# Ordering of the hu and hw buffers across the gated product and router weighting of the last two tiles in a hand-synchronised Flamingo block

A Trainium2 kernel in raw Bass, reviewed for correctness before it was run.

## The reference

~~~python
import numpy as np
import jax
import jax.numpy as jnp
def _softmax(x, axis=-1):
    return jax.nn.softmax(x, axis=axis)
def _gelu(x):
    return jax.nn.gelu(x, approximate=True)
def _silu(x):
    return jax.nn.silu(x)
def _sigmoid(x):
    return jax.nn.sigmoid(x)
def _layernorm(x, axis=-1, eps=1e-05):
    m = jnp.mean(x, axis=axis, keepdims=True)
    v = jnp.var(x, axis=axis, keepdims=True)
    return (x - m) / jnp.sqrt(v + eps)
def _scatter_add(tgt, idx, src, axis=0):
    return tgt.at[idx].add(src)
def _segment_sum(src, seg, n):
    return jax.ops.segment_sum(src, seg, n)
kernel_name = 'mk_flamingo_gated_d1_seqx_r8_e16fd3'
def setup_inputs(seed: int=0):
    np.random.seed(seed)
    _w = jnp.asarray
    def _rec_inputs():
        import jax
        import jax.numpy as jnp
        _rk = jax.random.key(seed)
        x = -0.0002928 + 1 * jax.random.normal(jax.random.fold_in(_rk, 1), (32, 64, 128), jnp.float32)
        _lenS = 64 - jax.random.randint(jax.random.fold_in(_rk, 7), (32,), 0, max(1, 64 // 4) + 1, jnp.int32)
        _lenS2 = 64 - jax.random.randint(jax.random.fold_in(_rk, 8), (32,), 0, max(1, 64 // 4) + 1, jnp.int32)
        _ctx_1024P = jax.random.normal(jax.random.fold_in(_rk, 11), (32, 16, 128), jnp.float32)
        _ctx_1024c = jax.random.dirichlet(jax.random.fold_in(_rk, 511), 0.3 * jnp.ones((16,), jnp.float32), (32, 64))
        _ctx_1024t = jnp.einsum('bsk,bkd->bsd', _ctx_1024c, _ctx_1024P)
        _ctx_1024t = _ctx_1024t * jax.lax.rsqrt(jnp.mean(jnp.square(_ctx_1024t)) + 1e-12) * 0.953939
        ctx_1024 = 2.81802e-05 + 1.00001 * (_ctx_1024t + 0.3 * jax.random.normal(jax.random.fold_in(_rk, 611), (32, 64, 128), jnp.float32))
        _g = jax.random.normal(jax.random.fold_in(_rk, 9001), (2, 1), jnp.float32)
        _g = jnp.sign(_g) * jnp.maximum(jnp.abs(_g), 1.0) + (_g == 0) * 1.0
        g_xattn = _g[0]
        g_ffn = _g[1]
        return (x, ctx_1024, g_xattn, g_ffn)
    x, ctx_1024, g_xattn, g_ffn = _rec_inputs()
    def _L0_xattn_setup():
        import jax, jax.numpy as jnp
        import numpy as np
        D_MODEL = 128
        N_HEADS = 16
        HEAD_DIM = D_MODEL // N_HEADS
        key = jax.random.key(seed)
        k1, k2, k3, k4, k5, k6 = jax.random.split(key, 6)
        B, T_q, T_kv = (4, 128, 512)
        s = 1.0 / np.sqrt(D_MODEL)
        return {'query': jax.random.normal(k1, (B, T_q, D_MODEL), dtype=jnp.float32), 'kv_source': jax.random.normal(k2, (B, T_kv, D_MODEL), dtype=jnp.float32), 'w_q': jax.random.normal(k3, (D_MODEL, D_MODEL), dtype=jnp.float32) * s, 'w_k': jax.random.normal(k4, (D_MODEL, D_MODEL), dtype=jnp.float32) * s, 'w_v': jax.random.normal(k5, (D_MODEL, D_MODEL), dtype=jnp.float32) * s, 'w_o': jax.random.normal(k6, (D_MODEL, D_MODEL), dtype=jnp.float32) * s}
    _L0_xattn_all = _L0_xattn_setup()
    _L0_xattn_in = {k: v for k, v in _L0_xattn_all.items() if k in ('w_q', 'w_k', 'w_v', 'w_o')}
    del _L0_xattn_all
    def _L0_ffn_setup():
        import jax, jax.numpy as jnp
        import numpy as np
        B, S, D = (2, 128, 128)
        E, K, F, FS = (8, 2, 64, 128)
        key = jax.random.key(seed)
        ks = jax.random.split(key, 9)
        s = lambda k, shape, fan: jax.random.normal(k, shape, jnp.float32) * fan ** (-0.5)
        return {'x': jax.random.normal(ks[0], (B, S, D), jnp.float32), 'Wr': s(ks[1], (D, E), D), 'Wg': s(ks[2], (E, D, F), D), 'Wu': s(ks[3], (E, D, F), D), 'Wd': s(ks[4], (E, F, D), F), 'Sg': s(ks[5], (D, FS), D), 'Su': s(ks[6], (D, FS), D), 'Sd': s(ks[7], (FS, D), FS), 'expert_bias': jnp.zeros((E,), jnp.float32)}
    _L0_ffn_all = _L0_ffn_setup()
    _L0_ffn_in = {k: v for k, v in _L0_ffn_all.items() if k in ('Wr', 'Wg', 'Wu', 'Wd', 'Sg', 'Su', 'Sd', 'expert_bias')}
    del _L0_ffn_all
    return {'x': x, 'ctx_1024': ctx_1024, 'g_xattn': g_xattn, 'g_ffn': g_ffn, 'L0_xattn_w_q': _L0_xattn_in['w_q'], 'L0_xattn_w_k': _L0_xattn_in['w_k'], 'L0_xattn_w_v': _L0_xattn_in['w_v'], 'L0_xattn_w_o': _L0_xattn_in['w_o'], 'L0_ffn_Wr': _L0_ffn_in['Wr'], 'L0_ffn_Wg': _L0_ffn_in['Wg'], 'L0_ffn_Wu': _L0_ffn_in['Wu'], 'L0_ffn_Wd': _L0_ffn_in['Wd'], 'L0_ffn_Sg': _L0_ffn_in['Sg'], 'L0_ffn_Su': _L0_ffn_in['Su'], 'L0_ffn_Sd': _L0_ffn_in['Sd'], 'L0_ffn_expert_bias': _L0_ffn_in['expert_bias']}
def reference(x, ctx_1024, g_xattn, g_ffn, L0_xattn_w_q, L0_xattn_w_k, L0_xattn_w_v, L0_xattn_w_o, L0_ffn_Wr, L0_ffn_Wg, L0_ffn_Wu, L0_ffn_Wd, L0_ffn_Sg, L0_ffn_Su, L0_ffn_Sd, L0_ffn_expert_bias):
    import jax
    import jax.numpy as jnp
    def _L0_xattn_ref(query, kv_source, w_q, w_k, w_v, w_o):
        import jax, jax.numpy as jnp
        import numpy as np
        D_MODEL = 128
        N_HEADS = 16
        HEAD_DIM = D_MODEL // N_HEADS
        B, T_q, _ = query.shape
        T_kv = kv_source.shape[1]
        q = (query @ w_q.T).reshape(B, T_q, N_HEADS, HEAD_DIM)
        k = (kv_source @ w_k.T).reshape(B, T_kv, N_HEADS, HEAD_DIM)
        v = (kv_source @ w_v.T).reshape(B, T_kv, N_HEADS, HEAD_DIM)
        scale = HEAD_DIM ** (-0.5)
        attn = jax.nn.softmax(jnp.einsum('bqhd,bkhd->bhqk', q, k) * scale, axis=-1)
        out = jnp.einsum('bhqk,bkhd->bqhd', attn, v).reshape(B, T_q, D_MODEL)
        return out @ w_o.T
    def _L0_ffn_ref(x, Wr, Wg, Wu, Wd, Sg, Su, Sd, expert_bias):
        import jax, jax.numpy as jnp
        import numpy as np
        B, S, D = (2, 128, 128)
        E, K, F, FS = (8, 2, 64, 128)
        b, s, d = x.shape
        xf = x.reshape(-1, d)
        T = xf.shape[0]
        logits = xf @ Wr + expert_bias
        top_v, top_i = jax.lax.top_k(logits, K)
        probs = jax.nn.softmax(top_v, axis=-1)
        rw = jnp.zeros_like(logits).at[jnp.arange(T)[:, None], top_i].set(probs)
        gate = jnp.einsum('td,edf->tef', xf, Wg)
        up = jnp.einsum('td,edf->tef', xf, Wu)
        h = jax.nn.silu(gate) * up
        eo = jnp.einsum('tef,efd->ted', h, Wd)
        out = jnp.einsum('te,ted->td', rw, eo)
        out = out + jax.nn.silu(xf @ Sg) * (xf @ Su) @ Sd
        return out.reshape(b, s, d)
    x = x + jnp.tanh(g_xattn[0]) * _L0_xattn_ref(_layernorm(x, axis=-1), ctx_1024, L0_xattn_w_q, L0_xattn_w_k, L0_xattn_w_v, L0_xattn_w_o)
    x = x + jnp.tanh(g_ffn[0]) * _L0_ffn_ref(_layernorm(x, axis=-1), L0_ffn_Wr, L0_ffn_Wg, L0_ffn_Wu, L0_ffn_Wd, L0_ffn_Sg, L0_ffn_Su, L0_ffn_Sd, L0_ffn_expert_bias)
    return x
_drawn_inputs = setup_inputs
def setup_inputs(seed=0):
    import zlib
    import numpy as np
    out = dict(_drawn_inputs(seed))
    spreads = {'L0_ffn_expert_bias': (0.0, 0.1)}
    factors = {}
    for name, (base, spread) in spreads.items():
        noise = np.random.default_rng([zlib.crc32(name.encode()), seed]).standard_normal(out[name].shape)
        drawn = base * np.exp(spread * noise) if base else spread * noise
        out[name] = jnp.asarray(drawn.astype(out[name].dtype))
    for name, factor in factors.items():
        out[name] = (out[name] * factor).astype(out[name].dtype)
    return out
~~~

## The kernel before

This version failed with a data race:

~~~text
RaceCondition: Single-core race (core 0)
WRITE(hu) without proper synchronization with prior op READ(hu) which is Pool instruction #223, but this WRITE is only synchronized with Pool instructions through #222.
Prior Instruction I-619 :  PL TensorTensor wait:S[hu_ready0]>=15 out=[dt.float32@hw_set:[[640, 128], [1, 384]]] in=[dt.float32@hu_set:[[640, 128], [1, 384]], dt.float32@rw_set:[[10, 128], [1, 6], [0, 64]]] op=AluOpType.mult  update:S[hw_ready0]++1
Current Instruction I-1058 : DVE TensorTensor wait:S[sg_done0]>=16 out=[dt.float32@hu_set:[[640, 128], [1, 384]]] in=[dt.float32@sg_set:[[640, 128], [1, 384]], dt.float32@ps_u_set:[[512, 128], [1, 384]]] op=AluOpType.mult  update:S[hu_ready0]++1
~~~

~~~python
from contextlib import ExitStack
import concourse.bass as bass
from concourse import mybir
F32 = mybir.dt.float32
F32R = mybir.dt.float32r
U32 = mybir.dt.uint32
ALU = mybir.AluOpType
ACT = mybir.ActivationFunctionType
AX = mybir.AxisListType
P = 128
SEQ = 64
SEQS = P // SEQ
HEADS, HD = 16, 8
PAIRS = HEADS // 2
QUADS = 4
SCALE = HD ** -0.5
EPS = 1e-5
EXPERTS, FE, FS = 8, 64, 128
F0 = 6 * FE
F1 = 2 * FE + FS
FALL = F0 + F1
CHUNKS = FALL // P
FILL = {(0, -1): 4, (0, 0): 4, (1, 0): 4, (0, 1): 0, (1, 1): 2, 3: 5, 2: 2}
C_ID, C_MASK, C_IOTA, C_ONES, C_END = 0, 128, 132, 140, 204
A_Q, A_K, A_V, A_O, A_END = 0, 128, 256, 384, 512
E_G0, E_U0, E_R = 0, F0, 2 * F0
E_G1 = E_R + EXPERTS
E_U1 = E_G1 + F1
E_D = E_U1 + F1
E_END = E_D + CHUNKS * P
def block_kernel(nc, x, ctxT, gates, consts, w_attn, w_ffn, expert_bias, out):
    n_tiles = x.shape[0] // P
    x_tiles = x.rearrange("(t p) d -> p t d", p=P)
    out_tiles = out.rearrange("(t p) d -> t p d", p=P)
    last = n_tiles - 1
    with ExitStack() as stack:
        def sbuf(name, shape, dt=F32):
            return stack.enter_context(nc.sbuf_tensor(name, shape, dt))
        def sem(name):
            return stack.enter_context(nc.semaphore(name))
        cst = sbuf("cst", [P, C_END])
        wa = sbuf("wa", [P, A_END])
        we = sbuf("we", [P, E_END])
        we_hi = sbuf("we_hi", [P, E_D], F32R)
        we_lo = sbuf("we_lo", [P, E_D], F32R)
        bias = sbuf("bias", [P, EXPERTS])
        g_in = sbuf("g_in", [P, 2])
        g_tanh = sbuf("g_tanh", [P, 2])
        zeros = sbuf("zeros", [P, P])
        pows = sbuf("pows", [P, 3])
        ident = cst[:, C_ID:C_ID + P]
        head_mask = cst[:, C_MASK:C_MASK + 4]
        iota = cst[:, C_IOTA:C_IOTA + EXPERTS]
        x_all = sbuf("x_all", [P, n_tiles, P])
        ctx = sbuf("ctx", [P, 2, P])
        st1 = sbuf("st1", [P, 6])
        mv1 = sbuf("mv1", [P, 2])
        ve1 = sbuf("ve1", [P, 1])
        rstd1 = sbuf("rstd1", [P, 1])
        xln = sbuf("xln", [P, 2, P])
        xlnT = sbuf("xlnT", [P, P])
        qT = sbuf("qT", [P, 2, P])
        kT = sbuf("kT", [P, P])
        km = sbuf("km", [P, 2, SEQS, 4, SEQ])
        vx = sbuf("vx", [P, 2, SEQS * QUADS, 2, 48])
        row_max = sbuf("row_max", [P, HEADS])
        probs = sbuf("probs", [P, 2, HEADS, SEQ])
        pT = sbuf("pT", [P, PAIRS, P])
        rden = sbuf("rden", [P, P])
        oT = sbuf("oT", [P, P])
        st2 = sbuf("st2", [P, 6])
        mv2 = sbuf("mv2", [P, 2])
        ve2 = sbuf("ve2", [P, 1])
        rstd2 = sbuf("rstd2", [P, 1])
        x2ln = sbuf("x2ln", [P, P])
        x2h = sbuf("x2h", [P, P], F32R)
        x2l = sbuf("x2l", [P, P], F32R)
        logits = sbuf("logits", [P, EXPERTS])
        top = sbuf("top", [P, 8])
        top_at = sbuf("top_at", [P, 8], U32)
        top_atf = sbuf("top_atf", [P, 8])
        e21 = sbuf("e21", [P, 1])
        den2 = sbuf("den2", [P, 1])
        half_p = sbuf("half_p", [P, 2])
        pick = sbuf("pick", [P, 2, EXPERTS])
        rw = sbuf("rw", [P, EXPERTS + FS // FE])
        th = sbuf("th", [P, FALL])
        sg = sbuf("sg", [P, FALL])
        hu = sbuf("hu", [P, FALL])
        hw = sbuf("hw", [P, FALL])
        hT = sbuf("hT", [P, CHUNKS, P])
        def bank(name):
            return stack.enter_context(nc.psum_tensor(name, [P, 512], F32))
        ps_s = stack.enter_context(nc.psum_tensor("ps_s", [P, HEADS, SEQ], F32))
        ps_t = [bank("ps_t0"), bank("ps_t1")]
        ps_g, ps_u, ps_qkv, ps_o = bank("ps_g"), bank("ps_u"), bank("ps_qkv"), bank("ps_o")
        Q, K, V, Y2 = (ps_qkv[:, P * i:P * (i + 1)] for i in range(4))
        O, X2T, Y1 = (ps_o[:, P * i:P * (i + 1)] for i in range(3))
        XT = ps_t[0][:, 3 * P:4 * P]
        D = ps_t[1][:, 0:P]
        consts_in, attn_in, ffn_in, small_in = sem("consts_in"), sem("attn_in"), sem("ffn_in"), sem("small_in")
        x_in = [sem("x_in0"), sem("x_in1"), sem("x_in2")]
        ctx_in = [sem("ctx_in0"), sem("ctx_in1")]
        stored = sem("stored")
        zeros_set = sem("zeros_set")
        we_hi_ready, we_lo_ready = sem("we_hi_ready"), sem("we_lo_ready")
        pows_ready, vx_zeroed, rw_half, gates_ready = sem("pows_ready"), sem("vx_zeroed"), sem("rw_half"), sem("gates_ready")
        st1_done, mv1_ready, rstd1_ready, ve1_done, xln_ready = sem("st1_done"), sem("mv1_ready"), sem("rstd1_ready"), sem("ve1_done"), sem("xln_ready")
        xT_ready, xlnT_ready, qkv_ready = sem("xT_ready"), sem("xlnT_ready"), sem("qkv_ready")
        kT_ready, vx_ready, km_ready = sem("kT_ready"), sem("vx_ready"), sem("km_ready")
        s_half_done, scores_ready = sem("s_half_done"), sem("scores_ready")
        max_done = [sem("max_done0"), sem("max_done1")]
        shifted = [sem("shifted0"), sem("shifted1")]
        probs_ready = [sem("probs_ready0"), sem("probs_ready1")]
        pT_ready = [sem("pT_ready0"), sem("pT_ready1")]
        pT_copied = [sem("pT_copied0"), sem("pT_copied1")]
        den_ready, rden_done, pv_ready, oT_ready, y1_ready = sem("den_ready"), sem("rden_done"), sem("pv_ready"), sem("oT_ready"), sem("y1_ready")
        x1_done, st2_done, mv2_ready, ve2_done, rstd2_ready = sem("x1_done"), sem("st2_done"), sem("mv2_ready"), sem("ve2_done"), sem("rstd2_ready")
        x2ln_ready, x2T_ready, x2h_ready, x2l_ready = sem("x2ln_ready"), sem("x2T_ready"), sem("x2h_ready"), sem("x2l_ready")
        g_ready = [sem("g_ready0"), sem("g_ready1")]
        u_ready = [sem("u_ready0"), sem("u_ready1")]
        th_ready = [sem("th_ready0"), sem("th_ready1")]
        sg_done = [sem("sg_done0"), sem("sg_done1")]
        hu_ready = [sem("hu_ready0"), sem("hu_ready1")]
        hw_ready = [sem("hw_ready0"), sem("hw_ready1")]
        logits_done, top_done, top_ready, e21_ready = sem("logits_done"), sem("top_done"), sem("top_ready"), sem("e21_ready")
        den2_done, p1_done, p2_done = sem("den2_done"), sem("p1_done"), sem("p2_done")
        picked, rw_done = sem("picked"), sem("rw_done")
        hT_ready = [sem("hT_ready0"), sem("hT_ready1")]
        hT_copied = [sem("hT_copied0"), sem("hT_copied1")]
        y2_ready, out_ready = sem("y2_ready"), sem("out_ready")
        block = stack.enter_context(nc.Block())
        def wait(eng, semaphore, value):
            if isinstance(value, int) and value <= 0:
                return
            eng.wait_ge(semaphore, value)
        def wait_apart(eng, semaphore, value, settled):
            if not isinstance(value, int):
                eng.wait_ge(settled, 1)
            wait(eng, semaphore, value)
        def run_steps(eng, step, ending):
            for s in range(-2, 4):
                step(s, s)
            with eng.Fori(4, last - 2, 2) as s:
                step(s, 4)
                step(s + 1, 5)
            for s in range(last - 1, last + 1):
                step(s, s)
            ending()
        def exists(t):
            return 0 <= t <= last
        def tile_of(array, t):
            return array[:, bass.ds(t, 1), :].rearrange("p o d -> p (o d)")
        part = [slice(0, F0), slice(F0, FALL)]
        g_cols = [slice(E_G0, E_G0 + F0), slice(E_G1, E_G1 + F1)]
        u_cols = [slice(E_U0, E_U0 + F0 + EXPERTS), slice(E_U1, E_U1 + F1)]
        width = [F0, F1]
        chunks = [range(F0 // P), range(F0 // P, CHUNKS)]
        s_banks = [ps_s[:, 8 * c:8 * c + 8, :].rearrange("p h k -> p (h k)") for c in range(2)]
        def gu_banks(f, k):
            return s_banks if f == 1 and k == last else (ps_g, ps_u)
        def probs_bank(c, k):
            return s_banks[c] if k == last else ps_t[c][:]
        def den_bank(k):
            return s_banks[0][:, 0:P] if k == last else D
        def v_window(slot, b, pair):
            c = pair % 2
            return vx[:, slot, QUADS * b + pair // 2, :, :].rearrange("p c w -> p (c w)")[:, 32 * c:32 * c + 32]
        loads = [slice(0, 2), slice(2, 4), slice(4, n_tiles)]
        def weigh(eng, t, k, f):
            if f == 0 or k >= last - 1:
                wait(eng, rw_done, t + 1)
            wait(eng, hu_ready[f], t + 1)
            e0, e1 = part[f].start // FE, part[f].stop // FE
            eng.tensor_tensor(hw[:, part[f]].rearrange("p (e f) -> p e f", f=FE),
                              hu[:, part[f]].rearrange("p (e f) -> p e f", f=FE),
                              rw[:, e0:e1].rearrange("p (e o) -> p e o", o=1).broadcast_to([P, e1 - e0, FE]),
                              ALU.mult).then_inc(hw_ready[f], 1)
        @block.sync
        def _(sp):
            def load_x(i):
                sp.dma_start(x_all[:, loads[i], :], x_tiles[:, loads[i], :]).then_inc(x_in[i], 16)
            def load_context(t, k):
                if k >= 2:
                    wait(sp, qkv_ready, t - 1)
                sp.dma_start(ctx[:, k % 2, :], ctxT[:, bass.ds(t * P, P)]).then_inc(ctx_in[k % 2], 16)
            def store(t, k):
                wait(sp, out_ready, t + 1)
                sp.dma_start(out_tiles[bass.ds(t, 1), :, :].rearrange("o p d -> p (o d)"), tile_of(x_all, t)).then_inc(stored, 16)
            load_x(0)
            sp.dma_start(wa[:], w_attn).then_inc(attn_in, 16)
            def step(s, k):
                if exists(k + 2):
                    load_context(s + 2, k + 2)
                if k == -1:
                    load_x(1)
                    load_x(2)
                if exists(k - 4):
                    store(s - 4, k - 4)
            def ending():
                for t in range(last - 3, last + 1):
                    store(t, t)
            run_steps(sp, step, ending)
            sp.wait_ge(stored, 16 * n_tiles)
        @block.scalar
        def _(act):
            act.dma_start(cst[:], consts).then_inc(consts_in, 16)
            act.dma_start(g_in[:], gates.partition_broadcast(P)).then_inc(small_in, 16)
            act.dma_start(bias[:], expert_bias.partition_broadcast(P)).then_inc(small_in, 16)
            act.dma_start(we[:], w_ffn).then_inc(ffn_in, 16)
            act.wait_ge(small_in, 32)
            act.activation(g_tanh[:], g_in[:], ACT.Tanh).then_inc(gates_ready, 1)
            act.wait_ge(vx_zeroed, 1)
            def copy_norm(t, k):
                wait(act, xT_ready, t + 1)
                act.copy(xlnT[:], XT).then_inc(xlnT_ready, 1)
            def copy_queries_and_keys(t, k):
                wait(act, qkv_ready, t + 1)
                act.copy(qT[:, k % 2, :], Q)
                act.copy(kT[:], K).then_inc(kT_ready, 1)
            def copy_values(t, k):
                if k >= 2:
                    wait(act, pv_ready, t - 1)
                for h2 in range(2):
                    rows = slice(SEQ * h2, SEQ * (h2 + 1))
                    v_copy = act.copy(vx[rows, k % 2, :, :, HD * h2:HD * (h2 + 1)],
                                      V[rows, :].rearrange("p (bg c d) -> p bg c d", c=2, d=HD))
                v_copy.then_inc(vx_ready, 1)
            def exponentials(t, k, c):
                wait(act, shifted[c], t + 1)
                half = probs[:, k % 2, 8 * c:8 * c + 8, :]
                act.activation(half, half, ACT.Exp, scale=SCALE).then_inc(probs_ready[c], 1)
            def copy_probs(t, k, c):
                wait(act, pT_ready[c], t + 1)
                act.copy(pT[:, 4 * c:4 * c + 4, :], probs_bank(c, k).rearrange("p (c t) -> p c t", t=P)).then_inc(pT_copied[c], 1)
            def copy_second_norm(t, k):
                wait(act, x2T_ready, t + 1)
                act.copy(x2h[:], X2T).then_inc(x2h_ready, 1)
            def tanh(t, k, f):
                wait(act, g_ready[f], t + 1)
                act.activation(th[:, part[f]], gu_banks(f, k)[0][:, 0:width[f]], ACT.Tanh, scale=0.5).then_inc(th_ready[f], 1)
            def top_ratio(t, k):
                wait(act, top_ready, t + 1)
                act.activation(e21[:], top[:, 0:1], ACT.Exp, bias=top[:, 1:2], scale=-1.0).then_inc(e21_ready, 1)
            def copy_products(t, k, f):
                wait(act, hT_ready[f], t + 1)
                act.copy(hT[:, chunks[f][0]:chunks[f][-1] + 1, :],
                         ps_t[f][:, 0:len(chunks[f]) * P].rearrange("p (c t) -> p c t", t=P)).then_inc(hT_copied[f], 1)
            def step(s, k):
                if exists(k - 3):
                    copy_products(s - 3, k - 3, 0)
                if exists(k - 2):
                    copy_second_norm(s - 2, k - 2)
                if exists(k - 3):
                    copy_products(s - 3, k - 3, 1)
                if exists(k - 1):
                    copy_probs(s - 1, k - 1, 0)
                if exists(k + 1):
                    copy_queries_and_keys(s + 1, k + 1)
                if exists(k - 1):
                    copy_probs(s - 1, k - 1, 1)
                if exists(k - 2):
                    tanh(s - 2, k - 2, 0)
                    top_ratio(s - 2, k - 2)
                if exists(k + 1):
                    copy_values(s + 1, k + 1)
                if exists(k + 2):
                    copy_norm(s + 2, k + 2)
                if exists(k):
                    exponentials(s, k, 0)
                    exponentials(s, k, 1)
                if exists(k - 2):
                    tanh(s - 2, k - 2, 1)
                if k == last:
                    copy_probs(k, k, 0)
                    copy_probs(k, k, 1)
            def ending():
                t = last - 1
                copy_products(t - 1, t - 1, 0)
                copy_second_norm(t, t)
                copy_products(t - 1, t - 1, 1)
                tanh(t, t, 0)
                top_ratio(t, t)
                tanh(t, t, 1)
                copy_second_norm(last, last)
                tanh(last, last, 0)
                top_ratio(last, last)
                tanh(last, last, 1)
                for t in (last - 1, last):
                    copy_products(t, t, 0)
                    copy_products(t, t, 1)
            run_steps(act, step, ending)
        @block.gpsimd
        def _(pool):
            pool.memset(pows[:, 0:1], -0.5)
            pool.memset(pows[:, 2:3], EPS)
            pool.memset(pows[:, 1:2], -1.0).then_inc(pows_ready, 1)
            pool.memset(rw[:], 0.5).then_inc(rw_half, 1)
            pool.wait_ge(pows_ready, 1)
            pool.wait_ge(rw_half, 1)
            pool.wait_ge(consts_in, 16)
            def inverse_root(t, mv, ve, rstd, mv_ready, ve_done, rstd_ready):
                wait(pool, mv_ready, t + 1)
                pool.tensor_tensor(ve[:], mv[:, 1:2], pows[:, 2:3], ALU.add).then_inc(ve_done, 1)
                wait(pool, ve_done, t + 1)
                pool.tensor_tensor(rstd[:], ve[:], pows[:, 0:1], ALU.pow).then_inc(rstd_ready, 1)
            def masked_keys(t, k):
                wait(pool, kT_ready, t + 1)
                keys = kT[:].rearrange("p (b o k) -> p b o k", b=SEQS, o=1).broadcast_to([P, SEQS, 4, SEQ])
                mask = head_mask.rearrange("p (o j u) -> p o j u", o=1, u=1).broadcast_to([P, SEQS, 4, SEQ])
                pool.tensor_tensor(km[:, k % 2, :, :, :], keys, mask, ALU.mult).then_inc(km_ready, 1)
            def router_weights(t, k):
                wait_apart(pool, e21_ready, t + 1, pows_ready)
                pool.tensor_scalar(den2[:], e21[:], 2.0, 2.0, ALU.mult, ALU.add).then_inc(den2_done, 1)
                wait(pool, den2_done, t + 1)
                pool.tensor_tensor(half_p[:, 0:1], den2[:], pows[:, 1:2], ALU.pow).then_inc(p1_done, 1)
                wait_apart(pool, top_ready, t + 1, pows_ready)
                pool.tensor_copy(top_atf[:], top_at[:])
                wait(pool, p1_done, t + 1)
                pool.tensor_tensor(half_p[:, 1:2], e21[:], half_p[:, 0:1], ALU.mult).then_inc(p2_done, 1)
                wait_apart(pool, p2_done, t + 1, pows_ready)
                for i in range(2):
                    pick_i = pool.tensor_scalar(pick[:, i, :], iota, top_atf[:, i:i + 1], half_p[:, i:i + 1],
                                                ALU.is_equal, ALU.mult)
                pick_i.then_inc(picked, 1)
                if k == last:
                    wait(pool, hw_ready[1], t)
                wait(pool, picked, t + 1)
                pool.tensor_tensor(rw[:, 0:EXPERTS], pick[:, 0, :], pick[:, 1, :], ALU.add).then_inc(rw_done, 1)
            def step(s, k):
                if exists(k - 2):
                    inverse_root(s - 2, mv2, ve2, rstd2, mv2_ready, ve2_done, rstd2_ready)
                if exists(k - 3):
                    weigh(pool, s - 3, k - 3, 1)
                if exists(k + 2):
                    inverse_root(s + 2, mv1, ve1, rstd1, mv1_ready, ve1_done, rstd1_ready)
                if exists(k + 1):
                    masked_keys(s + 1, k + 1)
                if exists(k - 2):
                    router_weights(s - 2, k - 2)
                    weigh(pool, s - 2, k - 2, 0)
            def ending():
                t = last - 1
                inverse_root(t, mv2, ve2, rstd2, mv2_ready, ve2_done, rstd2_ready)
                weigh(pool, t - 1, t - 1, 1)
                inverse_root(last, mv2, ve2, rstd2, mv2_ready, ve2_done, rstd2_ready)
                router_weights(t, t)
                weigh(pool, t, t, 0)
                router_weights(last, last)
                weigh(pool, last, last, 0)
            run_steps(pool, step, ending)
        @block.vector
        def _(dve):
            dve.memset(zeros[:], 0.0).then_inc(zeros_set, 1)
            dve.memset(vx[:], 0.0).then_inc(vx_zeroed, 1)
            def split_weights():
                dve.wait_ge(ffn_in, 16)
                dve.tensor_copy(we_hi[:], we[:, 0:E_D]).then_inc(we_hi_ready, 1)
                dve.wait_ge(we_hi_ready, 1)
                dve.tensor_tensor(we_lo[:], we[:, 0:E_D], we_hi[:].bitcast(F32), ALU.subtract).then_inc(we_lo_ready, 1)
            def first_stats(t, k):
                for i, tiles in enumerate(loads):
                    if k == tiles.start:
                        dve.wait_ge(x_in[i], 16)
                dve.bn_stats(st1[:], tile_of(x_all, t)).then_inc(st1_done, 1)
            def first_mean(t, k):
                if not exists(k - 4):
                    dve.wait_ge(st1_done, k + 1)
                dve.bn_aggr(mv1[:], st1[:]).then_inc(mv1_ready, 1)
            def first_norm(t, k):
                wait(dve, rstd1_ready, t + 1)
                dve.tensor_scalar(xln[:, k % 2, :], tile_of(x_all, t), mv1[:, 0:1], rstd1[:, 0:1], ALU.subtract, ALU.mult) \
                   .then_inc(xln_ready, 1)
            def maximum(t, k, c):
                if c == 0:
                    wait(dve, scores_ready, t + 1)
                heads = slice(8 * c, 8 * c + 8)
                dve.tensor_reduce(row_max[:, heads], ps_s[:, heads, :], AX.X, ALU.max).then_inc(max_done[c], 1)
            def shift(t, k, c):
                wait(dve, max_done[c], t + 1)
                heads = slice(8 * c, 8 * c + 8)
                dve.tensor_tensor(probs[:, k % 2, heads, :], ps_s[:, heads, :],
                                  row_max[:, heads].rearrange("p (h o) -> p h o", o=1).broadcast_to([P, 8, SEQ]),
                                  ALU.subtract).then_inc(shifted[c], 1)
            def inverse_denominators(t, k):
                wait(dve, den_ready, t + 1)
                dve.reciprocal(rden[:], den_bank(k)).then_inc(rden_done, 1)
            def attention_output(t, k):
                wait(dve, pv_ready, t + 1)
                wait(dve, rden_done, t + 1)
                dve.tensor_tensor(oT[:], O, rden[:], ALU.mult).then_inc(oT_ready, 1)
            def first_residual(t, k):
                if k == 0:
                    dve.wait_ge(gates_ready, 1)
                wait(dve, y1_ready, t + 1)
                dve.scalar_tensor_tensor(tile_of(x_all, t), Y1, g_tanh[:, 0:1], tile_of(x_all, t),
                                         ALU.mult, ALU.add).then_inc(x1_done, 1)
            def second_stats(t, k):
                wait_apart(dve, x1_done, t + 1, gates_ready)
                dve.bn_stats(st2[:], tile_of(x_all, t)).then_inc(st2_done, 1)
            def second_mean(t, k):
                wait_apart(dve, st2_done, t + 1, gates_ready)
                dve.bn_aggr(mv2[:], st2[:]).then_inc(mv2_ready, 1)
            def second_norm(t, k):
                wait(dve, rstd2_ready, t + 1)
                dve.tensor_scalar(x2ln[:], tile_of(x_all, t), mv2[:, 0:1], rstd2[:, 0:1], ALU.subtract, ALU.mult) \
                   .then_inc(x2ln_ready, 1)
            def second_norm_rest(t, k):
                wait(dve, x2h_ready, t + 1)
                dve.tensor_tensor(x2l[:], X2T, x2h[:].bitcast(F32), ALU.subtract).then_inc(x2l_ready, 1)
            def router_top(t, k):
                if k == 0:
                    dve.wait_ge(small_in, 32)
                wait(dve, u_ready[0], t + 1)
                dve.tensor_tensor(logits[:], ps_u[:, F0:F0 + EXPERTS], bias[:], ALU.add).then_inc(logits_done, 1)
                wait_apart(dve, logits_done, t + 1, gates_ready)
                dve.max(top[:], logits[:]).then_inc(top_done, 1)
            def router_index(t, k):
                wait_apart(dve, top_done, t + 1, gates_ready)
                dve.max_index(top_at[:], top[:], logits[:]).then_inc(top_ready, 1)
            def gated(t, k, f):
                wait(dve, th_ready[f], t + 1)
                dve.scalar_tensor_tensor(sg[:, part[f]], th[:, part[f]], 1.0, gu_banks(f, k)[0][:, 0:width[f]],
                                         ALU.add, ALU.mult).then_inc(sg_done[f], 1)
            def gated_up(t, k, f):
                if f == 1:
                    wait(dve, u_ready[f], t + 1)
                wait(dve, sg_done[f], t + 1)
                dve.tensor_tensor(hu[:, part[f]], sg[:, part[f]], gu_banks(f, k)[1][:, 0:width[f]], ALU.mult) \
                   .then_inc(hu_ready[f], 1)
            def second_residual(t, k):
                wait(dve, y2_ready, t + 1)
                dve.scalar_tensor_tensor(tile_of(x_all, t), Y2, g_tanh[:, 1:2], tile_of(x_all, t),
                                         ALU.mult, ALU.add).then_inc(out_ready, 1)
            def step(s, k):
                if exists(k + 2):
                    first_stats(s + 2, k + 2)
                if exists(k - 2):
                    first_residual(s - 2, k - 2)
                    second_stats(s - 2, k - 2)
                if exists(k - 3):
                    gated(s - 3, k - 3, 1)
                if exists(k - 2):
                    second_mean(s - 2, k - 2)
                if exists(k - 3):
                    gated_up(s - 3, k - 3, 1)
                if exists(k - 2):
                    second_norm(s - 2, k - 2)
                if exists(k - 4):
                    second_residual(s - 4, k - 4)
                if exists(k + 2):
                    first_mean(s + 2, k + 2)
                if exists(k):
                    maximum(s, k, 0)
                if exists(k - 2):
                    second_norm_rest(s - 2, k - 2)
                if exists(k):
                    maximum(s, k, 1)
                    shift(s, k, 0)
                if exists(k - 2):
                    router_top(s - 2, k - 2)
                if exists(k):
                    shift(s, k, 1)
                if exists(k - 2):
                    router_index(s - 2, k - 2)
                if exists(k + 2):
                    first_norm(s + 2, k + 2)
                if exists(k - 1):
                    inverse_denominators(s - 1, k - 1)
                    attention_output(s - 1, k - 1)
                if exists(k - 2):
                    gated(s - 2, k - 2, 0)
                    gated_up(s - 2, k - 2, 0)
                if k == -1:
                    split_weights()
            def ending():
                t = last - 1
                first_residual(t, t)
                second_stats(t, t)
                gated(t - 1, t - 1, 1)
                second_mean(t, t)
                gated_up(t - 1, t - 1, 1)
                second_norm(t, t)
                second_residual(t - 2, t - 2)
                second_norm_rest(t, t)
                inverse_denominators(last, last)
                attention_output(last, last)
                router_top(t, t)
                router_index(t, t)
                first_residual(last, last)
                second_stats(last, last)
                gated(t, t, 0)
                second_mean(last, last)
                gated_up(t, t, 0)
                gated(t, t, 1)
                second_norm(last, last)
                gated_up(t, t, 1)
                second_residual(t - 1, t - 1)
                second_norm_rest(last, last)
                router_top(last, last)
                weigh(dve, t, t, 1)
                router_index(last, last)
                for f in range(2):
                    gated(last, last, f)
                    gated_up(last, last, f)
                weigh(dve, last, last, 1)
                second_residual(t, t)
                second_residual(last, last)
            run_steps(dve, step, ending)
        @block.tensor
        def _(pe):
            def keep_warm(count, bank):
                for _ in range(count):
                    pe.matmul(bank[:, 0:P], zeros[:], zeros[:], start=True, stop=True)
            def norm_transposed(t, k):
                if k == 0:
                    pe.wait_ge(consts_in, 16)
                wait(pe, xln_ready, t + 1)
                pe.transpose(XT, xln[:, k % 2, :], ident).then_inc(xT_ready, 1)
            def projections(t, k):
                if k == 0:
                    pe.wait_ge(attn_in, 16)
                wait(pe, ctx_in[k % 2], (t - (k % 2)) * 8 + 16)
                if exists(k - 5):
                    wait(pe, out_ready, t - 4)
                else:
                    wait(pe, vx_ready, t)
                wait(pe, xlnT_ready, t + 1)
                pe.matmul(K, wa[:, A_K:A_K + P], ctx[:, k % 2, :], start=True, stop=True)
                pe.matmul(Q, wa[:, A_Q:A_Q + P], xlnT[:], start=True, stop=True)
                for b in range(SEQS):
                    for h2 in range(2):
                        mm = pe.matmul(V[SEQ * h2:SEQ * (h2 + 1), SEQ * b:SEQ * (b + 1)],
                                       ctx[:, k % 2, SEQ * b:SEQ * (b + 1)], wa[:, A_V + SEQ * h2:A_V + SEQ * (h2 + 1)],
                                       start=True, stop=True, tile_position=(0, SEQ * h2))
                mm.then_inc(qkv_ready, 1)
            def scores(t, k, half):
                if half == 0:
                    if k == last:
                        wait(pe, shifted[1], t)
                    wait(pe, km_ready, t + 1)
                else:
                    wait(pe, s_half_done, t + 1)
                for b in range(SEQS):
                    for quad in (half, half + 2):
                        rows = slice(32 * quad, 32 * quad + 32)
                        cols = slice(SEQ * b, SEQ * (b + 1))
                        mm = pe.matmul(ps_s[cols, 4 * quad:4 * quad + 4, :], qT[rows, k % 2, cols], km[rows, k % 2, b, :, :],
                                       start=True, stop=True, tile_position=(32 * quad, SEQ * b))
                mm.then_inc(scores_ready if half else s_half_done, 1)
            def probs_transposed(t, k, c):
                if c == 0 and not exists(k - 2):
                    wait(pe, xlnT_ready, min(t + 3, n_tiles))
                if exists(k - 2) and k < last:
                    wait(pe, hT_copied[c], t - 1)
                wait(pe, probs_ready[c], t + 1)
                for i in range(4):
                    h = 8 * c + 2 * i
                    mm = pe.transpose(probs_bank(c, k)[:, P * i:P * (i + 1)],
                                      probs[:, k % 2, h:h + 2, :].rearrange("p h k -> p (h k)"), ident)
                mm.then_inc(pT_ready[c], 1)
            def denominators(t, k):
                wait(pe, pT_copied[0], t + 1)
                wait(pe, pT_copied[1], t + 1)
                for c in range(2):
                    for quad in range(QUADS):
                        mm = pe.matmul(den_bank(k)[32 * quad:32 * quad + 32, :], cst[:, C_ONES + 32 * c:C_ONES + 32 * (c + 1)],
                                       pT[:, 2 * quad + c, :], start=(c == 0), stop=(c == 1), tile_position=(0, 32 * quad))
                mm.then_inc(den_ready, 1)
            def weighted_values(t, k):
                if k < 4:
                    wait(pe, vx_ready, t + 1)
                if k == last:
                    wait(pe, x2l_ready, t)
                for b in range(SEQS):
                    cols = slice(SEQ * b, SEQ * (b + 1))
                    for c in range(2):
                        for quad in range(QUADS):
                            pair = 2 * quad + c
                            mm = pe.matmul(O[32 * quad:32 * quad + 32, cols], v_window(k % 2, b, pair), pT[:, pair, cols],
                                           start=(c == 0), stop=(c == 1), tile_position=(0, 32 * quad))
                mm.then_inc(pv_ready, 1)
            def output_projection(t, k):
                wait(pe, oT_ready, t + 1)
                pe.matmul(Y1, oT[:], wa[:, A_O:A_O + P], start=True, stop=True).then_inc(y1_ready, 1)
            def second_norm_transposed(t, k):
                wait(pe, x2ln_ready, t + 1)
                pe.transpose(X2T, x2ln[:], ident).then_inc(x2T_ready, 1)
            def three_passes(ps, cols, ready):
                out_cols = ps[:, 0:cols.stop - cols.start]
                pe.matmul(out_cols, x2h[:], we_lo[:, cols], start=True, stop=False)
                pe.matmul(out_cols, x2h[:], we_hi[:, cols], start=False, stop=False)
                pe.matmul(out_cols, x2l[:], we_hi[:, cols], start=False, stop=True).then_inc(ready, 1)
            def gate(t, k, f):
                if f == 1 and k < last:
                    wait(pe, sg_done[0], t + 1)
                three_passes(gu_banks(f, k)[0], g_cols[f], g_ready[f])
            def up(t, k, f):
                if f == 0:
                    if k == 0:
                        pe.wait_ge(we_lo_ready, 1)
                    if k == last:
                        wait(pe, hu_ready[1], t)
                    wait(pe, x2l_ready, t + 1)
                elif k < last:
                    wait(pe, hu_ready[0], t + 1)
                three_passes(gu_banks(f, k)[1], u_cols[f], u_ready[f])
            def products_transposed(t, k, f):
                if f == 0 and k + 4 <= last:
                    wait(pe, xlnT_ready, t + 5)
                wait(pe, hw_ready[f], t + 1)
                for i, c in enumerate(chunks[f]):
                    mm = pe.transpose(ps_t[f][:, P * i:P * (i + 1)], hw[:, P * c:P * (c + 1)], ident)
                mm.then_inc(hT_ready[f], 1)
            def down(t, k, f):
                if f == 0:
                    if exists(k + 4):
                        wait(pe, vx_ready, t + 5)
                    elif exists(k - 1):
                        wait(pe, out_ready, t)
                wait(pe, hT_copied[f], t + 1)
                for c in chunks[f]:
                    mm = pe.matmul(Y2, hT[:, c, :], we[:, E_D + P * c:E_D + P * (c + 1)],
                                   start=(c == 0), stop=(c == CHUNKS - 1))
                if f == 1:
                    mm.then_inc(y2_ready, 1)
            pe.wait_ge(zeros_set, 1)
            keep_warm(9, ps_u)
            def step(s, k):
                if exists(k):
                    scores(s, k, 1)
                if exists(k - 1):
                    probs_transposed(s - 1, k - 1, 0)
                if exists(k - 2):
                    second_norm_transposed(s - 2, k - 2)
                if exists(k - 3):
                    products_transposed(s - 3, k - 3, 1)
                if exists(k + 1):
                    projections(s + 1, k + 1)
                keep_warm(FILL.get((0, k), 0), ps_g)
                if exists(k - 1):
                    probs_transposed(s - 1, k - 1, 1)
                keep_warm(FILL.get((1, k), 0), ps_g)
                if exists(k - 2):
                    up(s - 2, k - 2, 0)
                    gate(s - 2, k - 2, 0)
                if exists(k - 1):
                    denominators(s - 1, k - 1)
                    weighted_values(s - 1, k - 1)
                if exists(k + 2):
                    norm_transposed(s + 2, k + 2)
                if exists(k + 1):
                    scores(s + 1, k + 1, 0)
                if exists(k - 3):
                    down(s - 3, k - 3, 0)
                if exists(k - 1):
                    output_projection(s - 1, k - 1)
                if exists(k - 2):
                    gate(s - 2, k - 2, 1)
                if exists(k - 3):
                    down(s - 3, k - 3, 1)
                if exists(k - 2):
                    up(s - 2, k - 2, 1)
                if k == last:
                    probs_transposed(k, k, 0)
                    probs_transposed(k, k, 1)
                if exists(k - 2):
                    products_transposed(s - 2, k - 2, 0)
            def ending():
                t = last - 1
                second_norm_transposed(t, t)
                products_transposed(t - 1, t - 1, 1)
                denominators(last, last)
                down(t - 1, t - 1, 0)
                weighted_values(last, last)
                up(t, t, 0)
                gate(t, t, 0)
                down(t - 1, t - 1, 1)
                output_projection(last, last)
                gate(t, t, 1)
                up(t, t, 1)
                second_norm_transposed(last, last)
                up(last, last, 0)
                gate(last, last, 0)
                gate(last, last, 1)
                up(last, last, 1)
                for f in range(2):
                    products_transposed(t, t, f)
                for f in range(2):
                    down(t, t, f)
                keep_warm(FILL[3], ps_t[0])
                for f in range(2):
                    products_transposed(last, last, f)
                keep_warm(FILL[2], ps_g)
                for f in range(2):
                    down(last, last, f)
            run_steps(pe, step, ending)
def kernel(x, ctx_1024, g_xattn, g_ffn, L0_xattn_w_q, L0_xattn_w_k, L0_xattn_w_v, L0_xattn_w_o, L0_ffn_Wr,
           L0_ffn_Wg, L0_ffn_Wu, L0_ffn_Wd, L0_ffn_Sg, L0_ffn_Su, L0_ffn_Sd, L0_ffn_expert_bias):
    import numpy as np
    import concourse.bacc as bacc
    from concourse.bass_utils import run_bass_kernel_spmd
    shape = x.shape
    rows = shape[0] * shape[1]
    consts = np.zeros((P, C_END), np.float32)
    r = np.arange(P)
    consts[r, C_ID + r] = 1
    consts[r, C_MASK + r % 32 // HD] = 1
    consts[:, C_IOTA:C_IOTA + EXPERTS] = np.arange(EXPERTS)
    for c in range(2):
        for d in range(HD):
            consts[r, C_ONES + 32 * c + 16 * c + HD * (r // SEQ) + d] = 1
    wv = np.asarray(L0_xattn_w_v).reshape(PAIRS, 2, HD, P).transpose(1, 0, 2, 3).reshape(P, P)
    w_attn = np.concatenate([np.asarray(L0_xattn_w_q).T, np.asarray(L0_xattn_w_k).T, wv.T, np.asarray(L0_xattn_w_o).T], axis=1)
    def features(w, shared):
        return np.concatenate([np.asarray(w).transpose(1, 0, 2).reshape(P, EXPERTS * FE), np.asarray(shared)], axis=1)
    wg, wu = features(L0_ffn_Wg, L0_ffn_Sg), features(L0_ffn_Wu, L0_ffn_Su)
    wd = np.concatenate([np.asarray(L0_ffn_Wd).reshape(EXPERTS * FE, P), np.asarray(L0_ffn_Sd)], axis=0)
    wd = wd.reshape(CHUNKS, P, P).transpose(1, 0, 2).reshape(P, CHUNKS * P)
    w_ffn = np.concatenate([wg[:, :F0], wu[:, :F0], np.asarray(L0_ffn_Wr), wg[:, F0:], wu[:, F0:], wd], axis=1)
    arrays = {
        "x": np.asarray(x).reshape(rows, P),
        "ctxT": np.asarray(ctx_1024).reshape(rows, P).T,
        "gates": np.concatenate([np.asarray(g_xattn), np.asarray(g_ffn)]),
        "consts": consts,
        "w_attn": w_attn,
        "w_ffn": w_ffn,
        "expert_bias": np.asarray(L0_ffn_expert_bias),
    }
    arrays = {k: np.ascontiguousarray(v) for k, v in arrays.items()}
    nc = bacc.Bacc("TRN2", target_bir_lowering=False, num_devices=1)
    args = [nc.dram_tensor(k, v.shape, mybir.dt.from_np(v.dtype), kind="ExternalInput").ap() for k, v in arrays.items()]
    out = nc.dram_tensor("out", (rows, P), F32, kind="ExternalOutput").ap()
    block_kernel(nc, *args, out)
    got = run_bass_kernel_spmd(nc, [arrays], core_ids=[0])
    return got.results[0]["out"].reshape(shape)
~~~

## The change

The kernel runs a gated cross-attention and mixture-of-experts block over 16 row tiles as a software pipeline on five engines, with hand-placed semaphores. The single `hu` and `hw` buffers are reused by every tile, and the drain after the main steps runs tiles 14 and 15 closely together. For the last tile, `gated_up` now waits until the previous tile's weighting has read `hu`, and `weigh` waits until the previous tile's transposes have read `hw`. Earlier tiles keep the ordering they already get from the PE chain.

~~~diff
--- before.py
+++ after.py
@@ -169,8 +169,10 @@
         loads = [slice(0, 2), slice(2, 4), slice(4, n_tiles)]
         def weigh(eng, t, k, f):
             if f == 0 or k >= last - 1:
                 wait(eng, rw_done, t + 1)
+            if k == last:
+                wait(eng, hT_ready[f], t)
             wait(eng, hu_ready[f], t + 1)
             e0, e1 = part[f].start // FE, part[f].stop // FE
             eng.tensor_tensor(hw[:, part[f]].rearrange("p (e f) -> p e f", f=FE),
                               hu[:, part[f]].rearrange("p (e f) -> p e f", f=FE),
@@ -424,8 +426,10 @@
                                          ALU.add, ALU.mult).then_inc(sg_done[f], 1)
             def gated_up(t, k, f):
                 if f == 1:
                     wait(dve, u_ready[f], t + 1)
+                if k == last:
+                    wait(dve, hw_ready[f], t)
                 wait(dve, sg_done[f], t + 1)
                 dve.tensor_tensor(hu[:, part[f]], sg[:, part[f]], gu_banks(f, k)[1][:, 0:width[f]], ALU.mult) \
                    .then_inc(hu_ready[f], 1)
             def second_residual(t, k):
~~~

## The check

The check is the build for the chip, then a run in the instruction-level simulator with its race detector on. The run must end, and the outputs must be finite and agree with the reference within bounds. The ways it can end:

A. it passes
B. a data race: two accesses to the same memory (SBUF, PSUM or DRAM) that nothing orders, a PSUM bank conflict among them
C. a semaphore race: a wait that different increments can meet, or an increment or clear that is not ordered with a wait and can change what the wait sees
D. deadlock or hang: instructions wait on each other for ever, whether the build finds the cycle, the simulator stops, or the run times out
E. NaN or inf turns up in an output or on the way
F. wrong values: finite, but they differ from the reference by more than the check allows
G. a read of memory that was never written or still holds another tile's data, or an access out of bounds
H. the build refuses the kernel: no space, an operand or instruction that the hardware rules do not allow, or a check of the builder such as low-precision accumulation
I. the chip stops the program with an error

## The review, before the run

There are 2048 rows, so `n_tiles` is 16 and `last` is 15. `Fori(4, 13, 2)` runs steps 4 to 13 with k fixed at 4 or 5. Steps 14, 15 and `ending` are static. The new `k == last` waits are therefore emitted only for tile 15, with constant value 15.

**hu, part 0 (the reported race).** Pool's `weigh(pool, t, t, 0)` for tile 14 reads `hu`, and DVE's `gated_up` for tile 15 overwrites it. DVE was ordered only up to Pool's `rw` write, through `rw_done` in `weigh(dve, t, t, 1)`. `wait(dve, hw_ready[f], t)` now needs `hw_ready[0] >= 15`. Tiles 0 to 14 make 15 increments, so the reading instruction itself is covered.

**hu, part 1.** The reader for tile 14 is DVE's own `weigh`, which makes the 15th increment of `hw_ready[1]`. The wait is met by an earlier DVE instruction.

**hu, tile 14.** It gets no new wait. PE's `products_transposed(13, f)` waited for `hw_ready[f] >= 14`. DVE then waits on later PE results: `g_ready[0]` through ACT's tanh for part 0, and `u_ready[1] >= 15` for part 1. Both are ordered.

**hw.** `wait(eng, hT_ready[f], t)` holds the tile 15 weighting until PE has transposed tile 14 (15 increments). Tile 14's overwrite follows tile 13's transposes through `hu_ready[0]` on Pool and `u_ready[0] >= 16` on DVE.

**Deadlock.**
- Pool's `weigh(14, 0)` needs `rw_done >= 15` and `hu_ready[0] >= 15`, both produced before DVE stops at `gated_up(15, 0)`.
- PE reaches `products_transposed(14, ·)` after `gate(15, 1)` and `up(15, 1)`, which have no waits. It then needs `hw_ready[0]` and `hw_ready[1]` at 15, neither of which depends on tile 15's weighting.
- Only then do Pool and DVE weigh tile 15.
- `down(14, 0)` needs `out_ready >= 14`, which `second_residual(13)` gave earlier. `down(15, 0)` needs `out_ready >= 15`, from `second_residual(14)`, whose input `down(14, 1)` precedes it on PE. There is no cycle.

**Two engines on `hw_ready[1]`.** This place deserves the least trust. Pool makes increments 1 to 14 and DVE makes 15 and 16. DVE's 15th follows Pool's 14th through PE's wait in `products_transposed(13, 1)` and then `u_ready[0]`. The 16th follows `rw_done >= 16`, which Pool sends after its own `wait(pool, hw_ready[1], t)`. It also follows `hT_ready[1] >= 15`, which PE sends after its wait for 15. Each threshold has one possible set of increments.

**Accesses after the old stopping point.**
- `rw`: router weights for tile 15 wait for `hw_ready[1] >= 15`, so DVE's tile 14 read is over.
- `e21`: ACT rewrites it after `top_ready >= 16`. DVE sends that after `rw_done >= 15`, so Pool's reads are over.
- `th`: tile 15's tanh follows PE's wait for `hu_ready[1] >= 15` in `up`, which is after `gated(14, 1)`.
- `ps_s` banks: reused by gate and up after both `pT_copied` waits and after `oT_ready >= 16`, so the denominator read is over.
- `ps_t`: `down(14, f)` waits for `hT_copied[f] >= 15` before `keep_warm` and the next transposes.
- `hT`: rewritten only after transposes that follow the earlier `down` in PE order.
- `ps_g` filler: comes after `hw_ready[1] >= 16`, hence after `gated(15, 0)` and its tanh.
- Y2: `out_ready` separates the DVE read from the next accumulation. The Trainium skill's "PSUM — Partial Sum Buffer" page says simultaneous access to one bank and quadrant by two engines is an error, and these waits rule it out.

**Shapes and numerics.** Part 1 uses `rw[:, 6:10]`; columns 8 and 9 hold the memset 0.5 for the shared expert. The half factor matches silu written with tanh. The diff changes no arithmetic. The three-pass split leaves a small risk in top-2 near-ties.

A 87%, B 5%, C 2%, D 2%, E 0.5%, F 2%, G 0.5%, H 0.5%, I 0.5%.

Forecast: A

## The result

The version passed the check.

## Why

**What the first run shows.** The version before failed with a race on `hu`. The earlier access was a Pool multiply reading 384 columns, and the later one a DVE write of the same width. 384 is `F0`, so this is part 0. The report says the write was "only synchronized with Pool instructions through #222", while the reader was #223.

By the code, the tile 14 pair fits. DVE's `weigh(dve, t, t, 1)` waits for `rw_done`, which Pool sends from its `rw` write. `weigh(pool, t, t, 0)` is the next Pool compute instruction after that write.

**Why only the last tile.** In the steady steps PE runs `products_transposed(s - 2, k - 2, 0)` at the end of a step, after waiting for `hw_ready[0]`. The next tile's `gate` comes later on PE, so its `th_ready` also orders DVE behind Pool's read of `hu`. In `ending`, PE issues `up` and `gate` for `last` before the `products_transposed(t, t, f)` loop. That chain no longer covers tile 15.

**The new `hu` wait.** `wait(dve, hw_ready[f], t)` has value 15 for tile 15. Tiles 0 to 14 give 15 increments, and the increment is attached to the reading multiply itself. For `f == 1` the 15th increment comes from DVE's own earlier `weigh`.

**The new `hw` wait.** `wait(eng, hT_ready[f], t)` makes the tile 15 weighting wait for PE's transposes of tile 14. Without it, `hu_ready[f]` and `rw_done` lead back only to PE work placed before those transposes. By reading, nothing else orders the overwrite on Pool or on DVE. The run of the version before left this wait out too, but what it reported was the `hu` race, so the need for this wait rests on the code.

**Why it ends.** On DVE, `gated_up(t, t, 0)`, `gated_up(t, t, 1)` and `weigh(dve, t, t, 1)` stand before the tile 15 `gated_up` calls. On Pool, `weigh(pool, t, t, 0)` stands before `router_weights(last, last)`. So both `hw_ready` counts reach 15 without tile 15's `hu`. PE can then transpose tile 14 and bring `hT_ready[f]` to 15, which releases the tile 15 weightings.

**Small slips (not run).**
- With `t - 1` in the `hu` wait, the count 14 stands for tile 13's weighting, and the reported race stays.
- With `t + 1`, DVE stands at `gated_up` for tile 15, part 0, needing `hw_ready[0]` at 16. The holder is Pool's later `weigh(pool, last, last, 0)`, which needs `hu_ready[0]` at 16 from that very `gated_up`. Both would stop.
- With `t + 1` in the `hw` wait, Pool's weighting would need the transposes of tile 15, which need that weighting.

**Two incrementers.** `hw_ready[1]` takes 14 increments from Pool and two from DVE. DVE's first follows PE's wait for 14, and `wait(pool, hw_ready[1], t)` together with `rw_done` separates the second.

**Not settled.** The pass covers both waits together. It does not show whether the `f == 1` half of the `hu` wait is needed. Nor does it show what the waits cost in time.

## On a chip

The pass shows order and values in the simulator only; nothing shown settles a chip run, including the numerics of the `F32R` three-pass products and of Pool's `ALU.pow`. The Trainium skill's "PSUM — Partial Sum Buffer" page says that two engines in one bank and quadrant at once raise an error on silicon, so the late reuse of `ps_s` and `ps_g` rests on the semaphore waits in the code.

## The review in hindsight

The forecast was right. Two steps decided it: counting that "`hw_ready[0] >= 15`" includes the reading multiply, and following Pool, DVE and PE through `ending` to see that neither count of 15 depends on tile 15's weighting. It also checked many of the accesses that the detector could have reported next, once the first race was gone.

There are two small gaps. The deadlock trace says PE reaches the tile 14 transposes after `gate(15, 1)` and `up(15, 1)`, "which have no waits". It passes over `up(last, last, 0)` shortly before them, which waits for `hu_ready[1]` at 15 and `x2l_ready` at 16. Both come from DVE instructions placed before the tile 15 `gated_up`, so the conclusion stands.

The list of reused buffers also omits `top` and `top_at`. The rewrite of `top` follows ACT's `top_ratio` for tile 14 through `th_ready[1]`. The rewrite of `top_at` follows Pool's read through `rw_done`.

## What to carry to other kernels

When the drain of a hand-synchronised pipeline issues work in another order than the steady loop, derive again the ordering of every single-buffered tensor there, because an order that came through a third engine can vanish. Put the wait on the increment attached to the reading instruction itself or to a later compute instruction of its engine: in the failed run, synchronising with the Pool instruction just before the reader was not enough. Then count the threshold against the increments in code order, so that the wait includes the earlier tile's access and needs nothing that the waiting instruction produces.
